# A change to a kernel

A Trainium2 kernel in raw Bass. Each change is traced through the code before it is run; then its result is given, and at the end why.

## The inputs

From the reference program:

~~~python
kernel_name = 'mk_rec_standalone_d1_rec_r8_511c1a'
~~~

The reference program's inputs, by name, type and shape:

~~~text
r_x_dense: float32 [512, 13]
r_x_sparse: int32 [512, 26]
L0_rec_emb_tables: float32 [26, 6250, 64]
L0_rec_w1: float32 [2002, 2002]
L0_rec_b1: float32 [2002]
L0_rec_w2: float32 [2002, 1]
L0_rec_b2: float32 [1]
~~~

## The kernel

This version passes the check below.

~~~python
from contextlib import ExitStack
import concourse.bass as bass
from concourse import mybir
ALU = mybir.AluOpType
ACT = mybir.ActivationFunctionType
AX = mybir.AxisListType
F32 = mybir.dt.float32
F32R = mybir.dt.float32r
I32 = mybir.dt.int32
U32 = mybir.dt.uint32
P = 128
BATCH, DENSE, FIELDS, VOCAB, K = 512, 13, 26, 6250, 64
PAIRS = FIELDS * (FIELDS - 1) // 2
HID = DENSE + FIELDS * K + PAIRS
BT = BATCH // P
ZT = FIELDS // 2
ROWS_G = FIELDS * FIELDS
HALF = FIELDS // 2
BLOCK_A = [9, 9, 7]
INNER = [n * HALF for n in BLOCK_A]
IT = len(BLOCK_A)
NT = ZT + IT
INNER_AT = [0, 0, DENSE]
ONES_AT = DENSE + INNER[-1]
KROWS = [P] * ZT + INNER[:-1] + [ONES_AT + 1]
CHUNKS = [[(0, 502), (502, 500)], [(1002, 500), (1502, 500)]]
HALF_AT = [0, 1002]
HALF_W = [1002, 1000]
HW = max(HALF_W)
RAW = 5
HL = 5
GROUPS = P // 4
PER_BANK = 4
ROUNDS = GROUPS // PER_BANK
AUX = 6
LEAD = 3
WARM = 20
PACED = 8
FETCH = 14
PIECES = ([(0, t, h) for t in range(ZT) for h in (0, 1)]
          + [(0, t, h) for h in (1, 0) for t in range(ZT, NT)]
          + [(1, t, 1) for t in range(NT)] + [(2, t, 0) for t in range(NT)])
PIECE = {key: n for n, key in enumerate(PIECES)}
CELLS = {(0, 0): {0: 0, 1: 4}, (0, 1): {0: 2},
         (1, 1): {1: 0, 2: 2, 3: 4},
         (2, 0): {2: 0, 3: 2}}
RINGED = [n for n, (ph, t, h) in enumerate(PIECES) if t < ZT]
def products(ph, t):
    return [("product", PIECE[ph, t, h], bt) for h in ((0, 1) if ph == 0 else (2 - ph,)) for bt in CELLS[ph, h]]
def inner_products(ph, h, bt):
    return [("product", PIECE[ph, t, h], bt) for t in range(ZT, NT)]
def mixed(a, b):
    out = []
    for n in range(max(len(a), len(b))):
        out += a[n:n + 1] + b[n:n + 1]
    return out
def make_steps():
    def gram(bt):
        return [("gram", bt, rnd) for rnd in range(ROUNDS)]
    todo = [("transpose", 0, 0)]
    for t in range(ZT - 1):
        p = products(0, t)
        todo += p[:1] + [("transpose", 0, t + 1)] + p[1:]
    p = products(0, ZT - 1)
    g = gram(0) + [("bounce", 0)] + gram(1) + [("bounce", 1)]
    w = [("split", n, (q,)) for n in IN_HALVES for q in (0, 1)]
    todo += [("constants",)] + g[:4] + p[:1] + g[4:7] + w[:1] + g[7:10] + w[1:2] + g[10:11] + w[2:3] + p[1:2]
    todo += g[11:13] + w[3:] + g[13:15] + [("inner", 0)] + g[15:] + p[2:]
    todo += inner_products(0, 1, 0)
    todo += mixed(inner_products(0, 0, 0), [("inner", 1), ("transpose", 1, 0)])
    todo += mixed(inner_products(0, 0, 1), [("transpose", 1, t) for t in (1, 2, 3)])
    for t in range(ZT - 4):
        p = products(1, t)
        todo += p[:-1] + [("transpose", 1, t + 4)] + p[-1:]
    p = [s for t in range(ZT - 4, ZT) for s in products(1, t)]
    for bt in (2, 3):
        g = gram(bt)
        for n in range(0, ROUNDS, 2):
            todo += [p.pop(0)] + g[n:n + 2]
        todo += [("bounce", bt)]
    todo += p[:4] + [("inner", 2)] + p[4:]
    todo += inner_products(1, 1, 1) + inner_products(1, 1, 2)[:1] + [("inner", 3)]
    todo += inner_products(1, 1, 2)[1:] + inner_products(1, 1, 3)
    todo += [s for t in range(ZT) for s in products(2, t)] + inner_products(2, 0, 2) + inner_products(2, 0, 3)
    steps, begun, split, loaded = [], 1 - LEAD, 0, 0
    left = [len(CELLS[ph, h]) for ph, t, h in PIECES]
    done = []
    for step in todo:
        if step[0] == "product":
            begun = max(begun, step[1])
        while True:
            if split in IN_HALVES and ("split", split, (1,)) in done:
                split += 1
            elif (split < min(begun + LEAD, len(PIECES) - 1) + 1 and (split < HL or left[split - HL] == 0)
                    and (split not in IN_HALVES or ("split", split, (1,)) in done)
                    and (split not in RINGED or RINGED.index(split) < loaded)):
                steps += [("split", split, (0, 1))]
                split += 1
            elif (loaded < len(RINGED) and RINGED[loaded] <= begun + FETCH
                  and (loaded < RAW or RINGED[loaded - RAW] < split)):
                steps.append(("load", loaded))
                loaded += 1
            else:
                break
        steps.append(step)
        if step[0] == "product":
            left[step[1]] -= 1
        done.append(step)
    return steps
IN_HALVES = [PIECE[0, t, 1] for t in (ZT, ZT + 1)]
STEPS = make_steps()
PRODUCTS = [s[1:] for s in STEPS if s[0] == "product"]
TRANSPOSES = [s[1:] for s in STEPS if s[0] == "transpose"]
W_SPLITS = [s for s in STEPS if s[0] == "split"]
SPLITS = [s for s in STEPS if s[0] in ("transpose", "inner")]
GRAMS = [s[1:] for s in STEPS if s[0] == "gram"]
AUX_USES = [[s for s in STEPS if s[0] in ("transpose", "gram") and s[2] % 2 == b] for b in range(2)]
COMPLETE = {}
for _k, (_n, _bt) in enumerate(PRODUCTS):
    if PIECES[_n][1] == NT - 1:
        COMPLETE[_k] = (PIECES[_n][0], CELLS[PIECES[_n][0], PIECES[_n][2]][_bt])
DRAINS = list(COMPLETE.values())
def split_count(bt, t):
    return SPLITS.index(("transpose", bt // 2, t) if t < ZT else ("inner", bt)) + 1
def w_split_count(n):
    return max(k for k, s in enumerate(W_SPLITS) if s[1] == n) + 1
def split_columns(n, qs):
    h = PIECES[n][2]
    return slice(CHUNKS[h][qs[0]][0] - HALF_AT[h], sum(CHUNKS[h][qs[-1]]) - HALF_AT[h])
def transposed_count(pair, t):
    return TRANSPOSES.index((pair, t)) + 1
def gram_count(bt, rnd):
    return GRAMS.index((bt, rnd)) + 1
def products_through(n):
    return max(k for k, p in enumerate(PRODUCTS) if p[0] == n) + 1
def build(nc, x_dense, x_sparse, emb, w1, b1, w2, b2, w_rows, out, gram_dram):
    with ExitStack() as ctx:
        def sb(name, shape, dt):
            return ctx.enter_context(nc.sbuf_tensor(name, shape, dt))
        def sem(name):
            return ctx.enter_context(nc.semaphore(name))
        x_idx = sb("x_idx", [P, BT, FIELDS], I32)
        field_base = sb("field_base", [P, BT, FIELDS], I32)
        wrap = sb("wrap", [P, BT, FIELDS], F32)
        wrapped = sb("wrapped", [P, BT, FIELDS], F32)
        row_idx = sb("row_idx", [P, BT, FIELDS], U32)
        w_row_idx = sb("w_row_idx", [P, IT], U32)
        dense = sb("dense", [P, BT, DENSE], F32)
        ones = sb("ones", [P, P], F32)
        ident = sb("ident", [P, P], F32)
        E = sb("E", [P, ZT, 2, 2, K], F32)
        ET = sb("ET", [P, GROUPS, 4, 32], F32)
        G = sb("G", [P, FIELDS, P], F32)
        x_in = sb("x_in", [P, BT, IT, P], F32)
        x_hi = sb("x_hi", [P, NT, BATCH], F32R)
        x_lo = sb("x_lo", [P, NT, BATCH], F32R)
        w_raw = sb("w_raw", [P, RAW, HW], F32)
        w_in = sb("w_in", [P, IT, HID], F32)
        w_hi = sb("w_hi", [P, HL, HW], F32R)
        w_lo = sb("w_lo", [P, HL, HW], F32R)
        w2_all = sb("w2_all", [P, HID], F32)
        b2_all = sb("b2_all", [P, 1], F32)
        parts = sb("parts", [P, BT, 4], F32)
        logit = sb("logit", [P, BT], F32)
        result = sb("result", [P, BT], F32)
        bank = [ctx.enter_context(nc.psum_tensor(f"bank{n}", [P, 512], F32)) for n in range(8)]
        idx_landed = sem("idx_landed")
        base_ready = sem("base_ready")
        idx_step = sem("idx_step")
        idx_ready = sem("idx_ready")
        w_row_idx_landed = sem("w_row_idx_landed")
        bias_landed = sem("bias_landed")
        consts_landed = sem("consts_landed")
        dense_landed = sem("dense_landed")
        ones_ready = sem("ones_ready")
        ident_ready = sem("ident_ready")
        et_pad_ready = sem("et_pad_ready")
        ones_row_ready = sem("ones_row_ready")
        w_in_landed = sem("w_in_landed")
        e_landed = [[sem(f"e_landed{t}_{r}") for r in range(2)] for t in range(ZT)]
        w_landed = [sem(f"w_landed{n}") for n in range(RAW)]
        dense_transposed = sem("dense_transposed")
        dense_copied = sem("dense_copied")
        e_transposed = sem("e_transposed")
        et0_ready = sem("et0_ready")
        et1_ready = sem("et1_ready")
        x_hi_ready = sem("x_hi_ready")
        x_split = sem("x_split")
        w_hi_ready = sem("w_hi_ready")
        w_split = sem("w_split")
        products_done = sem("products_done")
        cell_done = sem("cell_done")
        drained = sem("drained")
        gram_done = sem("gram_done")
        g_copied_act = sem("g_copied_act")
        g_copied_dve = sem("g_copied_dve")
        g_stored = sem("g_stored")
        x_in_landed = [sem(f"x_in_landed{bt}") for bt in range(BT)]
        logit_ready = sem("logit_ready")
        result_ready = sem("result_ready")
        out_stored = sem("out_stored")
        emb_rows = emb.rearrange("f v k -> (f v) k")
        z_rows = w1[DENSE:DENSE + FIELDS * K, :].rearrange("(t p) n -> t p n", p=P)
        def w_source(n):
            ph, t, h = PIECES[n]
            if t < ZT:
                return w_raw[0:P, RINGED.index(n) % RAW, 0:HALF_W[h]]
            return w_in[0:KROWS[t], t - ZT, HALF_AT[h]:HALF_AT[h] + HALF_W[h]]
        def w_parts(n):
            ph, t, h = PIECES[n]
            return (w_hi[0:KROWS[t], n % HL, 0:HALF_W[h]], w_lo[0:KROWS[t], n % HL, 0:HALF_W[h]])
        def x_parts(pair, t):
            b = slice(2 * pair * P, (2 * pair + 2) * P)
            return x_hi[:, t, b], x_lo[:, t, b]
        INNER_PARTS = [(KROWS[ZT], slice(0, IT - 1)), (KROWS[NT - 1], slice(IT - 1, IT))]
        def x_inner_parts(bt, rows, tiles):
            b = slice(bt * P, (bt + 1) * P)
            return [x[0:rows, ZT + tiles.start:ZT + tiles.stop, b] for x in (x_hi, x_lo)]
        def et_view(src, r, f):
            return src[64 * f:64 * f + 64, r * P:(r + 1) * P].rearrange("k (s g) -> k s g", s=4)
        def et_place(r, t, f):
            return ET[64 * r:64 * r + 64, :, :, 2 * t + f].rearrange("k g s -> k s g")
        def gram_view(src, s):
            v = src[32 * s:32 * s + FIELDS, 0:PER_BANK * 4 * FIELDS]
            return v.rearrange("i (g s j) -> i g s j", g=PER_BANK, s=4)[:, :, s, :]
        def gram_place(r, s, rnd):
            v = G[32 * r:32 * r + FIELDS, :, 32 * s + PER_BANK * rnd:32 * s + PER_BANK * (rnd + 1)]
            return v.rearrange("i j g -> i g j")
        block = ctx.enter_context(nc.Block())
        @block.sync
        def _(sp):
            sp.dma_start(x_idx[:], x_sparse.rearrange("(p t) f -> p t f", t=BT)).then_inc(idx_landed, 16)
            for step in STEPS:
                if step[0] == "load":
                    m = step[1]
                    ph, t, h = PIECES[RINGED[m]]
                    if 3 <= m < PACED:
                        sp.wait_ge(e_landed[(m - 3) // 2][(m - 3) % 2], 32)
                    if m >= RAW:
                        sp.wait_ge(w_split, w_split_count(RINGED[m - RAW]))
                    sp.dma_start(w_source(RINGED[m]), z_rows[t, :, HALF_AT[h]:HALF_AT[h] + HALF_W[h]])\
                      .then_inc(w_landed[m % RAW], 16)
                    if m == 2 * RAW:
                        sp.dma_start(w_in[ONES_AT:ONES_AT + 1, IT - 1, :], b1.rearrange("(a n) -> a n", a=1))\
                          .then_inc(bias_landed, 16)
                if step[0] == "constants":
                    sp.dma_start(w2_all[:], w2.rearrange("n o -> (o n)").partition_broadcast(P))\
                      .then_inc(consts_landed, 16)
                    sp.dma_start(b2_all[:], b2.partition_broadcast(P)).then_inc(consts_landed, 16)
                if step[0] == "bounce":
                    bt = step[1]
                    r = bt % 2
                    sp.wait_ge(g_copied_act, gram_count(bt, ROUNDS - 1))
                    sp.wait_ge(g_copied_dve, gram_count(bt, ROUNDS - 1))
                    sp.dma_start(gram_dram[bt].rearrange("(i j) b -> i j b", i=FIELDS), G[32 * r:32 * r + FIELDS])\
                      .then_inc(g_stored, 16)
                    sp.wait_ge(g_stored, 16 * (bt + 1))
                    if bt == 0:
                        sp.wait_ge(ones_row_ready, 1)
                    a0 = 0
                    for m, n in enumerate(BLOCK_A):
                        flat = gram_dram[bt, (FIELDS + 1) * a0:(FIELDS + 1) * (a0 + n), :]
                        sp.dma_start(x_in[INNER_AT[m]:INNER_AT[m] + INNER[m], bt, m, :],
                                     flat.rearrange("(a d) b -> a d b", a=n)[:, 1:1 + HALF, :])\
                          .then_inc(x_in_landed[bt], 16)
                        a0 += n
            sp.wait_ge(result_ready, 1)
            sp.dma_start(out.rearrange("(p t) o -> p (t o)", t=BT), result[:]).then_inc(out_stored, 16)
            sp.wait_ge(out_stored, 16)
        @block.gpsimd
        def _(pool):
            nc.gpsimd.iota(field_base[:], [[0, BT], [VOCAB, FIELDS]], base=0, channel_multiplier=0)\
              .then_inc(base_ready, 1)
            nc.gpsimd.memset(ones[:], 1.0).then_inc(ones_ready, 1)
            nc.gpsimd.memset(ET[:, :, :, FIELDS:32], 0.0).then_inc(et_pad_ready, 1)
            pool.wait_ge(ones_ready, 1)
            nc.gpsimd.affine_select(out=ident[:], in_=ones[:], compare_op=ALU.is_equal, fill=0.0, base=0,
                                    pattern=[[-1, P]], channel_multiplier=1).then_inc(ident_ready, 1)
            pool.wait_ge(idx_ready, 1)
            for pair in range(2):
                for t in range(ZT):
                    if pair == 1:
                        pool.wait_ge(e_transposed, transposed_count(0, t))
                    for r in range(2):
                        for f in range(2):
                            at = row_idx[:, 2 * pair + r, 2 * t + f:2 * t + f + 1]
                            nc.gpsimd.indirect_dma_start(
                                out=E[:, t, r, f, :], out_offset=None, in_=emb_rows,
                                in_offset=bass.IndirectOffsetOnAxis(ap=at, axis=0)).then_inc(e_landed[t][r], 16)
                if pair == 0:
                    pool.wait_ge(w_row_idx_landed, 16)
                    for m in range(IT):
                        n = INNER_AT[m] + INNER[m]
                        nc.gpsimd.indirect_dma_start(
                            out=w_in[0:n, m, :], out_offset=None, in_=w1,
                            in_offset=bass.IndirectOffsetOnAxis(ap=w_row_idx[0:n, m:m + 1], axis=0))\
                          .then_inc(w_in_landed, 16)
        @block.scalar
        def _(act):
            act.dma_start(dense[:], x_dense.rearrange("(p t) d -> p t d", t=BT))\
               .then_inc(dense_landed, 16)
            act.dma_start(w_row_idx[:], w_rows).then_inc(w_row_idx_landed, 16)
            act.wait_ge(dense_transposed, 1)
            nc.scalar.copy(x_in[0:DENSE, :, IT - 1, :],
                           bank[AUX][0:DENSE, :].rearrange("p (a b) -> p a b", a=BT)).then_inc(dense_copied, 1)
            for step in STEPS:
                if step[0] == "split":
                    n, qs = step[1:]
                    if PIECES[n][1] < ZT:
                        m = RINGED.index(n)
                        act.wait_ge(w_landed[m % RAW], 16 * (m // RAW + 1))
                    else:
                        act.wait_ge(w_in_landed, 16 * IT)
                        act.wait_ge(bias_landed, 16)
                    if n >= HL:
                        act.wait_ge(products_done, products_through(n - HL))
                    cols = split_columns(n, qs)
                    nc.scalar.copy(w_parts(n)[0][:, cols], w_source(n)[:, cols]).then_inc(w_hi_ready, 1)
                if step[0] == "transpose":
                    pair, t = step[1:]
                    src = bank[AUX + t % 2]
                    act.wait_ge(e_transposed, transposed_count(pair, t))
                    nc.scalar.copy(x_parts(pair, t)[0], src[:, 0:2 * P]).then_inc(x_hi_ready, 1)
                    if pair == 1:
                        act.wait_ge(gram_done, gram_count(1, ROUNDS - 1))
                    for r in ((0,), (0, 1))[pair]:
                        for f in range(2):
                            last = nc.scalar.copy(et_place(r, t, f), et_view(src, r, f))
                    last.then_inc(et0_ready, 1)
                if step[0] == "gram":
                    bt, rnd = step[1:]
                    act.wait_ge(gram_done, gram_count(bt, rnd))
                    if bt >= 2:
                        act.wait_ge(g_stored, 16 * (bt - 1))
                    for s in (0, 1):
                        last = nc.scalar.copy(gram_place(bt % 2, s, rnd), gram_view(bank[AUX + rnd % 2], s))
                    last.then_inc(g_copied_act, 1)
                if step[0] == "inner":
                    bt = step[1]
                    act.wait_ge(x_in_landed[bt], 16 * IT)
                    if bt == 0:
                        act.wait_ge(dense_copied, 1)
                        act.wait_ge(ones_row_ready, 1)
                    for rows, tiles in INNER_PARTS:
                        last = nc.scalar.copy(x_inner_parts(bt, rows, tiles)[0], x_in[0:rows, bt, tiles, :])
                    last.then_inc(x_hi_ready, 1)
            act.wait_ge(logit_ready, 1)
            act.wait_ge(consts_landed, 32)
            nc.scalar.activation(result[:], logit[:], ACT.Sigmoid, bias=b2_all[:, 0:1]).then_inc(result_ready, 1)
        @block.vector
        def _(dve):
            dve.wait_ge(idx_landed, 16)
            nc.vector.tensor_scalar(wrap[:], x_idx[:], 0.0, float(VOCAB), ALU.is_lt, ALU.mult).then_inc(idx_step, 1)
            dve.wait_ge(idx_step, 1)
            nc.vector.scalar_tensor_tensor(out=wrapped[:], in0=x_idx[:], scalar=float(VOCAB - 1), in1=wrap[:],
                                           op0=ALU.min, op1=ALU.add).then_inc(idx_step, 1)
            dve.wait_ge(idx_step, 2)
            dve.wait_ge(base_ready, 1)
            nc.vector.scalar_tensor_tensor(out=row_idx[:], in0=wrapped[:], scalar=0.0, in1=field_base[:],
                                           op0=ALU.max, op1=ALU.add).then_inc(idx_ready, 1)
            nc.vector.memset(x_in[96:ONES_AT + 1, :, IT - 1, :], 1.0).then_inc(ones_row_ready, 1)
            for step in STEPS:
                if step[0] == "split":
                    n, qs = step[1:]
                    dve.wait_ge(w_hi_ready, W_SPLITS.index(step) + 1)
                    cols = split_columns(n, qs)
                    hi, lo = [w[:, cols] for w in w_parts(n)]
                    nc.vector.tensor_tensor(lo, w_source(n)[:, cols], hi.bitcast(F32), ALU.subtract).then_inc(w_split, 1)
                if step[0] == "transpose":
                    pair, t = step[1:]
                    dve.wait_ge(x_hi_ready, SPLITS.index(step) + 1)
                    dve.wait_ge(et0_ready, transposed_count(pair, t))
                    hi, lo = x_parts(pair, t)
                    nc.vector.tensor_tensor(lo, bank[AUX + t % 2][:, 0:2 * P], hi.bitcast(F32), ALU.subtract)\
                      .then_inc(x_split, 1)
                    if pair == 0:
                        for f in range(2):
                            last = nc.vector.tensor_copy(et_place(1, t, f), et_view(bank[AUX + t % 2], 1, f))
                        last.then_inc(et1_ready, 1)
                if step[0] == "gram":
                    bt, rnd = step[1:]
                    dve.wait_ge(gram_done, gram_count(bt, rnd))
                    if bt >= 2:
                        dve.wait_ge(g_stored, 16 * (bt - 1))
                    for s in (2, 3):
                        last = nc.vector.tensor_copy(gram_place(bt % 2, s, rnd), gram_view(bank[AUX + rnd % 2], s))
                    last.then_inc(g_copied_dve, 1)
                if step[0] == "inner":
                    bt = step[1]
                    dve.wait_ge(x_hi_ready, SPLITS.index(step) + 1)
                    for rows, tiles in INNER_PARTS:
                        hi, lo = x_inner_parts(bt, rows, tiles)
                        last = nc.vector.tensor_tensor(lo, x_in[0:rows, bt, tiles, :], hi.bitcast(F32), ALU.subtract)
                    last.then_inc(x_split, 1)
                if step[0] == "product" and PIECES[step[1]][1] == NT - 1:
                    n, bt = step[1:]
                    ph, t, h = PIECES[n]
                    if (ph, CELLS[ph, h][bt]) == DRAINS[0]:
                        dve.wait_ge(consts_landed, 32)
                    for q, (at, width) in enumerate(CHUNKS[h]):
                        if q == 0:
                            dve.wait_ge(cell_done, DRAINS.index((ph, CELLS[ph, h][bt])) + 1)
                        else:
                            dve.wait_ge(products_done, PRODUCTS.index((n, bt)) + 1)
                        cell = bank[CELLS[ph, h][bt] + q][:, 0:width]
                        nc.vector.scalar_tensor_tensor(
                            out=cell, in0=cell, scalar=0.0, in1=w2_all[:, at:at + width], op0=ALU.max,
                            op1=ALU.mult, accum_out=parts[:, bt, 2 * h + q:2 * h + q + 1]).then_inc(drained, 1)
            dve.wait_ge(drained, 2 * len(DRAINS))
            nc.vector.tensor_reduce(logit[:], parts[:], AX.X, ALU.add).then_inc(logit_ready, 1)
        @block.tensor
        def _(pe):
            pe.wait_ge(ident_ready, 1)
            pe.wait_ge(dense_landed, 16)
            for bt in range(BT):
                last = nc.tensor.transpose(bank[AUX][0:DENSE, bt * P:(bt + 1) * P], dense[:, bt, :], ident[:])
            last.then_inc(dense_transposed, 1)
            for n in range(WARM):
                nc.tensor.matmul(bank[0][:, 0:P], ident[:], ones[:], start=True, stop=True)
            def wait_aux(step):
                uses = AUX_USES[step[2] % 2]
                n = uses.index(step)
                if n == 0:
                    if step[2] % 2 == 0:
                        pe.wait_ge(dense_copied, 1)
                elif uses[n - 1][0] == "transpose":
                    pair, t = uses[n - 1][1:]
                    if pair == 0:
                        pe.wait_ge(et1_ready, transposed_count(pair, t))
                    else:
                        pe.wait_ge(x_split, split_count(2 * pair, t))
                else:
                    pe.wait_ge(g_copied_act, gram_count(*uses[n - 1][1:]))
                    pe.wait_ge(g_copied_dve, gram_count(*uses[n - 1][1:]))
            for step in STEPS:
                if step[0] == "transpose":
                    pair, t = step[1:]
                    wait_aux(step)
                    for r in range(2):
                        pe.wait_ge(e_landed[t][r], 32 * (pair + 1))
                        last = nc.tensor.transpose(bank[AUX + t % 2][:, r * P:(r + 1) * P],
                                                   E[:, t, r, :, :].rearrange("p f k -> p (f k)"), ident[:])
                    last.then_inc(e_transposed, 1)
                if step[0] == "gram":
                    bt, rnd = step[1:]
                    r = bt % 2
                    wait_aux(step)
                    if rnd == 0:
                        if bt == 1:
                            pe.wait_ge(et1_ready, ZT)
                        else:
                            pe.wait_ge(et0_ready, ZT * (bt // 2 + 1))
                        if bt == 0:
                            pe.wait_ge(et_pad_ready, 1)
                    for q in range(PER_BANK):
                        e = ET[64 * r:64 * r + 64, PER_BANK * rnd + q]
                        last = nc.tensor.matmul(
                            bank[AUX + rnd % 2][:, q * 4 * FIELDS:(q + 1) * 4 * FIELDS],
                            e.rearrange("k s f -> k (s f)"), e[:, :, 0:FIELDS], start=True, stop=True)
                    last.then_inc(gram_done, 1)
                if step[0] == "product":
                    n, bt = step[1:]
                    ph, t, h = PIECES[n]
                    b0 = CELLS[ph, h][bt]
                    pe.wait_ge(w_split, w_split_count(n))
                    pe.wait_ge(x_split, split_count(bt, t))
                    if t == 0 and ph > 0:
                        pe.wait_ge(drained, 2 * (DRAINS.index((ph - 1, b0)) + 1))
                    hi, lo = w_parts(n)
                    xh = x_hi[0:KROWS[t], t, bt * P:(bt + 1) * P]
                    xl = x_lo[0:KROWS[t], t, bt * P:(bt + 1) * P]
                    for q, (at, width) in enumerate(CHUNKS[h]):
                        for m, (x, w) in enumerate(((xh, hi), (xh, lo), (xl, hi))):
                            cols = slice(at - HALF_AT[h], at - HALF_AT[h] + width)
                            last = nc.tensor.matmul(bank[b0 + q][:, 0:width], x, w[:, cols],
                                                    start=(t == 0 and m == 0), stop=(t == NT - 1 and m == 2))
                        if q == 0 and t == NT - 1:
                            last.then_inc(cell_done, 1)
                    last.then_inc(products_done, 1)
def kernel(r_x_dense, r_x_sparse, L0_rec_emb_tables, L0_rec_w1, L0_rec_b1, L0_rec_w2, L0_rec_b2):
    import numpy as np
    import concourse.bacc as bacc
    from concourse.bass_utils import run_bass_kernel_spmd
    triu = {}
    for i in range(FIELDS):
        for j in range(i + 1, FIELDS):
            triu[i, j] = DENSE + FIELDS * K + len(triu)
    w_rows = np.zeros((P, IT), np.uint32)
    w_rows[0:DENSE, IT - 1] = np.arange(DENSE)
    a0 = 0
    for m, n in enumerate(BLOCK_A):
        for a in range(n):
            for d in range(HALF):
                i, j = divmod((FIELDS + 1) * (a0 + a) + d + 1, FIELDS)
                w_rows[INNER_AT[m] + a * HALF + d, m] = triu[min(i, j), max(i, j)]
        a0 += n
    arrays = {
        "x_dense": np.ascontiguousarray(r_x_dense), "x_sparse": np.ascontiguousarray(r_x_sparse),
        "emb": np.ascontiguousarray(L0_rec_emb_tables), "w1": np.ascontiguousarray(L0_rec_w1),
        "b1": np.ascontiguousarray(L0_rec_b1), "w2": np.ascontiguousarray(L0_rec_w2),
        "b2": np.ascontiguousarray(L0_rec_b2), "w_rows": w_rows,
    }
    nc = bacc.Bacc("TRN2", target_bir_lowering=False, num_devices=1)
    args = [nc.dram_tensor(name, a.shape, mybir.dt.from_np(a.dtype), kind="ExternalInput").ap()
            for name, a in arrays.items()]
    out = nc.dram_tensor("out", (BATCH, 1), F32, kind="ExternalOutput").ap()
    gram_dram = nc.dram_tensor("gram_dram", (BT, ROWS_G, P), F32, kind="Internal").ap()
    build(nc, *args, out, gram_dram)
    return run_bass_kernel_spmd(nc, [arrays], core_ids=[0]).results[0]["out"]
~~~

## The check

Each version is built for the chip and then run in the instruction-level simulator with its race detector on. The run must end, and the outputs must be finite and agree with the reference within bounds. A version can fail by a data race, a semaphore race, a deadlock, NaN or inf, wrong values, a read of memory that it has not written, or a refusal by the build. The simulator fills memory that was never written with NaN and refuses most reads of bytes that still belong to an earlier tile.

## Change 1, to the kernel above

~~~diff
--- before.py
+++ after.py
@@ -57,21 +57,24 @@
 def make_steps():
     def gram(bt):
         return [("gram", bt, rnd) for rnd in range(ROUNDS)]
-    todo = [("transpose", 0, 0)]
-    for t in range(ZT - 1):
-        p = products(0, t)
-        todo += p[:1] + [("transpose", 0, t + 1)] + p[1:]
-    p = products(0, ZT - 1)
+    def first(t, h, bt):
+        return ("product", PIECE[0, t, h], bt)
+    todo = [("transpose", 0, 0), first(0, 0, 0), first(0, 1, 0), ("transpose", 0, 1), ("transpose", 1, 0)]
+    for t in range(1, ZT - 1):
+        todo += [first(t, 0, 0), ("transpose", 0, t + 1), first(t - 1, 0, 1), ("transpose", 1, t), first(t, 1, 0)]
+    t = ZT - 1
+    p = [first(t, 0, 0), first(t - 1, 0, 1), first(t, 1, 0), first(t, 0, 1)]
     g = gram(0) + [("bounce", 0)] + gram(1) + [("bounce", 1)]
     w = [("split", n, (q,)) for n in IN_HALVES for q in (0, 1)]
-    todo += [("constants",)] + g[:4] + p[:1] + g[4:7] + w[:1] + g[7:10] + w[1:2] + g[10:11] + w[2:3] + p[1:2]
-    todo += g[11:13] + w[3:] + g[13:15] + [("inner", 0)] + g[15:] + p[2:]
+    todo += [("constants",)] + p[:1] + g[:4] + [("transpose", 1, t)] + p[1:2] + g[4:7] + w[:1] + g[7:10] + w[1:2]
+    todo += g[10:11] + w[2:3] + p[2:3] + g[11:13] + w[3:] + g[13:15] + [("inner", 0)] + g[15:] + p[3:]
     todo += inner_products(0, 1, 0)
-    todo += mixed(inner_products(0, 0, 0), [("inner", 1), ("transpose", 1, 0)])
-    todo += mixed(inner_products(0, 0, 1), [("transpose", 1, t) for t in (1, 2, 3)])
+    todo += mixed(inner_products(0, 0, 0), [("inner", 1), ("transpose", 2, 0), ("transpose", 3, 0)])
+    for t in (1, 2, 3):
+        todo += inner_products(0, 0, 1)[t - 1:t] + [("transpose", 2, t), ("transpose", 3, t)]
     for t in range(ZT - 4):
         p = products(1, t)
-        todo += p[:-1] + [("transpose", 1, t + 4)] + p[-1:]
+        todo += p[:1] + [("transpose", 2, t + 4)] + p[1:2] + [("transpose", 3, t + 4)] + p[2:]
     p = [s for t in range(ZT - 4, ZT) for s in products(1, t)]
     for bt in (2, 3):
         g = gram(bt)
@@ -114,21 +117,28 @@
 W_SPLITS = [s for s in STEPS if s[0] == "split"]
 SPLITS = [s for s in STEPS if s[0] in ("transpose", "inner")]
 GRAMS = [s[1:] for s in STEPS if s[0] == "gram"]
-AUX_USES = [[s for s in STEPS if s[0] in ("transpose", "gram") and s[2] % 2 == b] for b in range(2)]
+GATHERS = TRANSPOSES
+AUX_USES = [s for s in STEPS if s[0] in ("transpose", "gram")]
 COMPLETE = {}
 for _k, (_n, _bt) in enumerate(PRODUCTS):
     if PIECES[_n][1] == NT - 1:
         COMPLETE[_k] = (PIECES[_n][0], CELLS[PIECES[_n][0], PIECES[_n][2]][_bt])
 DRAINS = list(COMPLETE.values())
 def split_count(bt, t):
-    return SPLITS.index(("transpose", bt // 2, t) if t < ZT else ("inner", bt)) + 1
+    return SPLITS.index(("transpose", bt, t) if t < ZT else ("inner", bt)) + 1
 def w_split_count(n):
     return max(k for k, s in enumerate(W_SPLITS) if s[1] == n) + 1
 def split_columns(n, qs):
     h = PIECES[n][2]
     return slice(CHUNKS[h][qs[0]][0] - HALF_AT[h], sum(CHUNKS[h][qs[-1]]) - HALF_AT[h])
-def transposed_count(pair, t):
-    return TRANSPOSES.index((pair, t)) + 1
+def transposed_count(bt, t):
+    return TRANSPOSES.index((bt, t)) + 1
+def et_count(bt, t):
+    by_dve = [s for s in TRANSPOSES if s[0] == 1]
+    by_act = [s for s in TRANSPOSES if s[0] != 1]
+    return (by_dve if bt == 1 else by_act).index((bt, t)) + 1
+def aux(step):
+    return AUX + AUX_USES.index(step) % 2
 def gram_count(bt, rnd):
     return GRAMS.index((bt, rnd)) + 1
 def products_through(n):
@@ -182,8 +192,8 @@
         dense_transposed = sem("dense_transposed")
         dense_copied = sem("dense_copied")
         e_transposed = sem("e_transposed")
-        et0_ready = sem("et0_ready")
-        et1_ready = sem("et1_ready")
+        et_ready_act = sem("et_ready_act")
+        et_ready_dve = sem("et_ready_dve")
         x_hi_ready = sem("x_hi_ready")
         x_split = sem("x_split")
         w_hi_ready = sem("w_hi_ready")
@@ -209,15 +219,15 @@
         def w_parts(n):
             ph, t, h = PIECES[n]
             return (w_hi[0:KROWS[t], n % HL, 0:HALF_W[h]], w_lo[0:KROWS[t], n % HL, 0:HALF_W[h]])
-        def x_parts(pair, t):
-            b = slice(2 * pair * P, (2 * pair + 2) * P)
+        def x_parts(bt, t):
+            b = slice(bt * P, (bt + 1) * P)
             return x_hi[:, t, b], x_lo[:, t, b]
         INNER_PARTS = [(KROWS[ZT], slice(0, IT - 1)), (KROWS[NT - 1], slice(IT - 1, IT))]
         def x_inner_parts(bt, rows, tiles):
             b = slice(bt * P, (bt + 1) * P)
             return [x[0:rows, ZT + tiles.start:ZT + tiles.stop, b] for x in (x_hi, x_lo)]
-        def et_view(src, r, f):
-            return src[64 * f:64 * f + 64, r * P:(r + 1) * P].rearrange("k (s g) -> k s g", s=4)
+        def et_view(src, f):
+            return src[64 * f:64 * f + 64, 0:P].rearrange("k (s g) -> k s g", s=4)
         def et_place(r, t, f):
             return ET[64 * r:64 * r + 64, :, :, 2 * t + f].rearrange("k g s -> k s g")
         def gram_view(src, s):
@@ -235,7 +245,8 @@
                     m = step[1]
                     ph, t, h = PIECES[RINGED[m]]
                     if 3 <= m < PACED:
-                        sp.wait_ge(e_landed[(m - 3) // 2][(m - 3) % 2], 32)
+                        r, z = GATHERS[m - 3]
+                        sp.wait_ge(e_landed[z][r], 32)
                     if m >= RAW:
                         sp.wait_ge(w_split, w_split_count(RINGED[m - RAW]))
                     sp.dma_start(w_source(RINGED[m]), z_rows[t, :, HALF_AT[h]:HALF_AT[h] + HALF_W[h]])\
@@ -277,17 +288,15 @@
             nc.gpsimd.affine_select(out=ident[:], in_=ones[:], compare_op=ALU.is_equal, fill=0.0, base=0,
                                     pattern=[[-1, P]], channel_multiplier=1).then_inc(ident_ready, 1)
             pool.wait_ge(idx_ready, 1)
-            for pair in range(2):
-                for t in range(ZT):
-                    if pair == 1:
-                        pool.wait_ge(e_transposed, transposed_count(0, t))
-                    for r in range(2):
-                        for f in range(2):
-                            at = row_idx[:, 2 * pair + r, 2 * t + f:2 * t + f + 1]
-                            nc.gpsimd.indirect_dma_start(
-                                out=E[:, t, r, f, :], out_offset=None, in_=emb_rows,
-                                in_offset=bass.IndirectOffsetOnAxis(ap=at, axis=0)).then_inc(e_landed[t][r], 16)
-                if pair == 0:
+            for k, (bt, t) in enumerate(GATHERS):
+                if bt >= 2:
+                    pool.wait_ge(e_transposed, transposed_count(bt - 2, t))
+                for f in range(2):
+                    at = row_idx[:, bt, 2 * t + f:2 * t + f + 1]
+                    nc.gpsimd.indirect_dma_start(
+                        out=E[:, t, bt % 2, f, :], out_offset=None, in_=emb_rows,
+                        in_offset=bass.IndirectOffsetOnAxis(ap=at, axis=0)).then_inc(e_landed[t][bt % 2], 16)
+                if k == 2 * ZT - 1:
                     pool.wait_ge(w_row_idx_landed, 16)
                     for m in range(IT):
                         n = INNER_AT[m] + INNER[m]
@@ -317,23 +326,23 @@
                     cols = split_columns(n, qs)
                     nc.scalar.copy(w_parts(n)[0][:, cols], w_source(n)[:, cols]).then_inc(w_hi_ready, 1)
                 if step[0] == "transpose":
-                    pair, t = step[1:]
-                    src = bank[AUX + t % 2]
-                    act.wait_ge(e_transposed, transposed_count(pair, t))
-                    nc.scalar.copy(x_parts(pair, t)[0], src[:, 0:2 * P]).then_inc(x_hi_ready, 1)
-                    if pair == 1:
-                        act.wait_ge(gram_done, gram_count(1, ROUNDS - 1))
-                    for r in ((0,), (0, 1))[pair]:
+                    bt, t = step[1:]
+                    src = bank[aux(step)]
+                    act.wait_ge(e_transposed, transposed_count(bt, t))
+                    nc.scalar.copy(x_parts(bt, t)[0], src[:, 0:P]).then_inc(x_hi_ready, 1)
+                    if bt != 1:
+                        if bt >= 2:
+                            act.wait_ge(gram_done, gram_count(bt - 2, ROUNDS - 1))
                         for f in range(2):
-                            last = nc.scalar.copy(et_place(r, t, f), et_view(src, r, f))
-                    last.then_inc(et0_ready, 1)
+                            last = nc.scalar.copy(et_place(bt % 2, t, f), et_view(src, f))
+                        last.then_inc(et_ready_act, 1)
                 if step[0] == "gram":
                     bt, rnd = step[1:]
                     act.wait_ge(gram_done, gram_count(bt, rnd))
                     if bt >= 2:
                         act.wait_ge(g_stored, 16 * (bt - 1))
                     for s in (0, 1):
-                        last = nc.scalar.copy(gram_place(bt % 2, s, rnd), gram_view(bank[AUX + rnd % 2], s))
+                        last = nc.scalar.copy(gram_place(bt % 2, s, rnd), gram_view(bank[aux(step)], s))
                     last.then_inc(g_copied_act, 1)
                 if step[0] == "inner":
                     bt = step[1]
@@ -367,23 +376,24 @@
                     hi, lo = [w[:, cols] for w in w_parts(n)]
                     nc.vector.tensor_tensor(lo, w_source(n)[:, cols], hi.bitcast(F32), ALU.subtract).then_inc(w_split, 1)
                 if step[0] == "transpose":
-                    pair, t = step[1:]
+                    bt, t = step[1:]
+                    src = bank[aux(step)]
                     dve.wait_ge(x_hi_ready, SPLITS.index(step) + 1)
-                    dve.wait_ge(et0_ready, transposed_count(pair, t))
-                    hi, lo = x_parts(pair, t)
-                    nc.vector.tensor_tensor(lo, bank[AUX + t % 2][:, 0:2 * P], hi.bitcast(F32), ALU.subtract)\
-                      .then_inc(x_split, 1)
-                    if pair == 0:
+                    if bt != 1:
+                        dve.wait_ge(et_ready_act, et_count(bt, t))
+                    hi, lo = x_parts(bt, t)
+                    nc.vector.tensor_tensor(lo, src[:, 0:P], hi.bitcast(F32), ALU.subtract).then_inc(x_split, 1)
+                    if bt == 1:
                         for f in range(2):
-                            last = nc.vector.tensor_copy(et_place(1, t, f), et_view(bank[AUX + t % 2], 1, f))
-                        last.then_inc(et1_ready, 1)
+                            last = nc.vector.tensor_copy(et_place(1, t, f), et_view(src, f))
+                        last.then_inc(et_ready_dve, 1)
                 if step[0] == "gram":
                     bt, rnd = step[1:]
                     dve.wait_ge(gram_done, gram_count(bt, rnd))
                     if bt >= 2:
                         dve.wait_ge(g_stored, 16 * (bt - 1))
                     for s in (2, 3):
-                        last = nc.vector.tensor_copy(gram_place(bt % 2, s, rnd), gram_view(bank[AUX + rnd % 2], s))
+                        last = nc.vector.tensor_copy(gram_place(bt % 2, s, rnd), gram_view(bank[aux(step)], s))
                     last.then_inc(g_copied_dve, 1)
                 if step[0] == "inner":
                     bt = step[1]
@@ -418,44 +428,38 @@
             for n in range(WARM):
                 nc.tensor.matmul(bank[0][:, 0:P], ident[:], ones[:], start=True, stop=True)
             def wait_aux(step):
-                uses = AUX_USES[step[2] % 2]
-                n = uses.index(step)
-                if n == 0:
-                    if step[2] % 2 == 0:
-                        pe.wait_ge(dense_copied, 1)
-                elif uses[n - 1][0] == "transpose":
-                    pair, t = uses[n - 1][1:]
-                    if pair == 0:
-                        pe.wait_ge(et1_ready, transposed_count(pair, t))
-                    else:
-                        pe.wait_ge(x_split, split_count(2 * pair, t))
+                n = AUX_USES.index(step) - 2
+                if n == -2:
+                    pe.wait_ge(dense_copied, 1)
+                if n < 0:
+                    return
+                kind, bt, k = AUX_USES[n]
+                if kind == "gram":
+                    pe.wait_ge(g_copied_act, gram_count(bt, k))
+                    pe.wait_ge(g_copied_dve, gram_count(bt, k))
+                elif bt == 1:
+                    pe.wait_ge(et_ready_dve, et_count(bt, k))
                 else:
-                    pe.wait_ge(g_copied_act, gram_count(*uses[n - 1][1:]))
-                    pe.wait_ge(g_copied_dve, gram_count(*uses[n - 1][1:]))
+                    pe.wait_ge(x_split, split_count(bt, k))
             for step in STEPS:
                 if step[0] == "transpose":
-                    pair, t = step[1:]
+                    bt, t = step[1:]
+                    pe.wait_ge(e_landed[t][bt % 2], 32 * (bt // 2 + 1))
                     wait_aux(step)
-                    for r in range(2):
-                        pe.wait_ge(e_landed[t][r], 32 * (pair + 1))
-                        last = nc.tensor.transpose(bank[AUX + t % 2][:, r * P:(r + 1) * P],
-                                                   E[:, t, r, :, :].rearrange("p f k -> p (f k)"), ident[:])
-                    last.then_inc(e_transposed, 1)
+                    nc.tensor.transpose(bank[aux(step)][:, 0:P], E[:, t, bt % 2, :, :].rearrange("p f k -> p (f k)"),
+                                        ident[:]).then_inc(e_transposed, 1)
                 if step[0] == "gram":
                     bt, rnd = step[1:]
                     r = bt % 2
                     wait_aux(step)
                     if rnd == 0:
-                        if bt == 1:
-                            pe.wait_ge(et1_ready, ZT)
-                        else:
-                            pe.wait_ge(et0_ready, ZT * (bt // 2 + 1))
+                        pe.wait_ge(et_ready_dve if bt == 1 else et_ready_act, et_count(bt, ZT - 1))
                         if bt == 0:
                             pe.wait_ge(et_pad_ready, 1)
                     for q in range(PER_BANK):
                         e = ET[64 * r:64 * r + 64, PER_BANK * rnd + q]
                         last = nc.tensor.matmul(
-                            bank[AUX + rnd % 2][:, q * 4 * FIELDS:(q + 1) * 4 * FIELDS],
+                            bank[aux(step)][:, q * 4 * FIELDS:(q + 1) * 4 * FIELDS],
                             e.rearrange("k s f -> k (s f)"), e[:, :, 0:FIELDS], start=True, stop=True)
                     last.then_inc(gram_done, 1)
                 if step[0] == "product":
~~~

### Trace

1. Hunks in order.
- `make_steps`: transposes become `("transpose", bt, t)`, one per batch tile. Batch tile 1 products trail by one t, and the transposes for batch tiles 2 and 3 are spread out.
- Tables: `GATHERS`, a single `AUX_USES`, `split_count`, `transposed_count`, `et_count`, `aux`.
- Semaphores `et0_ready`/`et1_ready` become `et_ready_act`/`et_ready_dve`.
- `x_parts` covers 128 columns; `et_view` reads bank columns 0:128.
- SP: paced loads 3..7 wait on `e_landed[z][r]`.
- Pool: gathers follow `GATHERS`; `w_in` gathers come after k == 25.
- ACT, DVE and PE: transpose and gram steps use `bank[aux(step)]`; `wait_aux` looks two uses back.

2. Transpose order: (0,0),(0,1),(1,0),(0,2),(1,1),(0,3),(1,2)... At t=11 come (0,12),(1,11); then (1,12) after `g[:4]`. That is 13+13 = 26 entries, so k = 25 is (1,12) and `k == 2 * ZT - 1` holds there. Next are (2,0),(3,0), then t=1,2,3 for both, then `t + 4` for t in 0..8, giving 4..12. All 52 exist.

3. Product set of phase 0. (t,0,0) and (t,1,0) run t=0..11 in the lists and 12 in `p`. (t-1,0,1) gives 0..10, then `p[1]` = (11,0,1) and `p[3]` = (12,0,1). Each cell sees t ascending, so `start=(t == 0 and m == 0)` opens each bank first. Each product follows its transpose: (0,0,1) comes after (1,0), (11,0,1) after (1,11), (12,0,1) after (1,12). In phase 1, product t follows the transposes up to t+3.

4. Does the weight ring still move? Piece 2t+h is (0,t,h). Product (t,0,0) needs split 2t, gated by `left[2t-5] == 0`, piece (t-3,1), finished. Product (t,1,0) needs split 2t+1, gated by piece (t-2,0), whose last product (t-2,0,1) stands in trip t-1. Middle trip t=5: split 11 needs piece 6 = (3,0), finished in trip 4. At t=11, split 25 needs piece 20, freed by (10,0,1), and `begun` = 22 allows 25.

5. The explicit half splits bypass the `left` test. `IN_HALVES` = [26, 27]. Splits of 26 wait on `products_through(21)`, product (10,1,0), long past. Splits of 27 wait on `products_through(22)`, whose last product is (11,0,1) = `p[1:2]`. `w[2:3]` comes after it in `todo`, so ACT waits only on an earlier step. Split 28 (piece 23) needs both halves of 27 and `begun` 25, available once `p[2:3]` and `w[3:]` have run. Split 29 needs piece 24, which closes with `p[3]` before the inner products. No cycle arises here.

6. Can gram(1) start before its data? It waits `et_count(1, 12)` = 13 on `et_ready_dve`. Transpose (1,12) sits after four grams and before `g[9]`. gram(0) waits 13 on `et_ready_act`: by then exactly the thirteen bt=0 transposes. For bt 2 and 3, `by_act` has 13 + 26 entries; (2,12) is 38 and (3,12) is 39. ACT increments once per bt != 1 transpose in that same order, so each count matches.

7. Rewriting ET: batch tile 2 overwrites partitions 0:64, batch tile 3 partitions 64:128. ACT waits `gram_count(bt - 2, ROUNDS - 1)`, 8 or 16, which is the last reader. For bt=3 the old bytes came from DVE; PE saw `et_ready_dve` at 13 before gram(1), so the overwrite is ordered through `gram_done`. DVE writing 64:128 for (1,12) while gram(0) reads partitions 0:64 touches disjoint bytes. The pad columns 26:32 are never rewritten and `et_pad_ready` is waited for at bt 0.

8. Aux banks. Use 0 goes to bank 6 behind `dense_copied`; use 1 goes to bank 7, where nothing was written earlier. Use 2, (1,0) in bank 6, waits for use 0 (0,0): `x_split` at 1. DVE's subtract follows `et_ready_act`, so ACT's three reads have finished. Use 4, (1,1), again in bank 6, waits for use 2 (1,0), `et_ready_dve` at 1: the copies are DVE's last reads and themselves sit behind `x_hi_ready`, covering ACT's read. A gram predecessor waits both `g_copied_*`. The mixed case, (1,12) after four grams, is taken by the `kind` branch. Each step's three engines compute the same `aux(step)`, and the step tuples are unique.

9. Do ACT and DVE meet in one bank and quadrant? For bt != 1 DVE waits `et_ready_act` first. For bt == 1 ACT only does the hi copy, and DVE waits `x_hi_ready`. Grams split quadrants 0,1 against 2,3 through `gram_view`. The Trainium skill's PSUM page says different quadrants of one bank run clean.

10. E slots `[t, bt % 2]`: the gather for (2,t) waits the transposition of (0,t), (3,t) that of (1,t). Two DMAs share `e_landed[t][bt % 2]`, and the waits are for the full 32 then 64. The DMA page says that only a DMA's full 16 means its data landed, which for two is the full sum. The second pair is issued only after PE's transpose, which itself passed 32, so no increment fills in early. SP's pacing uses `GATHERS[0..4]` = (0,0),(0,1),(1,0),(0,2),(1,1), unpacked `r, z`, all with r < 2; thresholds of 32 are met by gathers with no prior wait.

11. Deadlock over pool: the first 26 gathers wait for nothing in the step stream, then `w_in` is gathered, then waits begin on earlier transposes. SP's bounce waits on copies of earlier grams, and its loads wait for splits already emitted (`RINGED[loaded - RAW] < split`). ACT's ("inner", 0) needs bounce 0, which is earlier. Every wait points backward in STEPS or along PE → ACT → DVE in one step; for bt == 1 there is no ACT ET wait to starve.

12. Counts on `x_hi_ready` and `x_split`: one increment per SPLITS entry on each engine, 52 + 4. `split_count` uses the same tuples. `x_parts` writes [128,128] slices, and four batch tiles fill 512 columns, so every byte a product reads is written. Shapes: `et_view` gives [64,4,32], equal to `et_place`. No leftover use of `et0_ready`, `et1_ready` or `pair` remains; `last` is assigned before use in each branch.

13. Drains: the order (0,2),(0,0),(0,4) and the later ones is untouched, and bank reuse in phase 1 still waits `drained`. The riskiest new accesses are the PE writes to the alternating aux bank after a mixed predecessor, closed by the branch ending in `pe.wait_ge(x_split, split_count(bt, k))`, and the ET rewrite, closed by `gram_count(bt - 2, ROUNDS - 1)`. No fault was found; a pass is expected.

Verdict before the run: it passes the check (chance of passing: 92 in 100).

### Result

The version passed the check.

## Why change 1 passed

A near version failed with a data race:

~~~text
PsumBankConflict: PSUM bank conflict (core 0): DVE READ(bank6) and the earlier Activation READ(bank6) both use PSUM bank 6, partitions 0-31, and nothing orders them: the earlier instruction is Activation instruction #7 and engine DVE is only synchronized with Activation instructions through #6.
Prior Instruction I-560 : ACT TensorCopy out=[dt.float32@ET_set:[[4096, 64], [32, 4], [128, 32]]] in=[dt.float32@bank6_set:[[512, 64], [1, 128]]] 
Current Instruction I-1113 : DVE TensorTensor wait:S[x_hi_ready]>=1 out=[dt.float32r@x_lo_set:[[8192, 128], [1, 128]]] in=[dt.float32@bank6_set:[[512, 128], [1, 128]], dt.float32@x_hi_set:[[8192, 128], [1, 128]]] op=AluOpType.subtract  update:S[x_split]++1
~~~

From that version to this one:

~~~diff
--- before.py
+++ after.py
@@ -246,6 +246,6 @@
                     ph, t, h = PIECES[RINGED[m]]
                     if 3 <= m < PACED:
-                        bt, t = GATHERS[m - 3]
-                        sp.wait_ge(e_landed[t][bt], 32)
+                        r, z = GATHERS[m - 3]
+                        sp.wait_ge(e_landed[z][r], 32)
                     if m >= RAW:
                         sp.wait_ge(w_split, w_split_count(RINGED[m - RAW]))
@@ -380,4 +380,6 @@
                     src = bank[aux(step)]
                     dve.wait_ge(x_hi_ready, SPLITS.index(step) + 1)
+                    if bt != 1:
+                        dve.wait_ge(et_ready_act, et_count(bt, t))
                     hi, lo = x_parts(bt, t)
                     nc.vector.tensor_tensor(lo, src[:, 0:P], hi.bitcast(F32), ALU.subtract).then_inc(x_split, 1)
@@ -436,7 +438,8 @@
                     pe.wait_ge(g_copied_act, gram_count(bt, k))
                     pe.wait_ge(g_copied_dve, gram_count(bt, k))
+                elif bt == 1:
+                    pe.wait_ge(et_ready_dve, et_count(bt, k))
                 else:
                     pe.wait_ge(x_split, split_count(bt, k))
-                    pe.wait_ge(et_ready_dve if bt == 1 else et_ready_act, et_count(bt, k))
             for step in STEPS:
                 if step[0] == "transpose":
~~~

The easiest break is a transpose with `bt != 1`, where two engines read one aux bank. ACT copies `src[:, 0:P]` to `x_hi` and raises `x_hi_ready`, then reads the same bank twice more for `et_place(bt % 2, t, f)` before raising `et_ready_act`. DVE reads that bank for the `lo` subtract. `x_hi_ready` covers only ACT's first read. `dve.wait_ge(et_ready_act, et_count(bt, t))` covers the other two.

The near version lacked that line in the DVE block. Its message names I-560, an ACT copy from bank6 into ET, against I-1113, DVE's subtract, which waits only `x_hi_ready>=1`. Both are reads of bank 6 in partitions 0-31, and DVE was synchronized through ACT instruction #6 while the ET copy is #7. The deciding rule is in the message and the Trainium skill's PSUM page: two engines may not use one bank and quadrant unordered, even for reads.

With `bt == 1`, ACT makes only the `x_hi` copy, so `x_hi_ready` suffices. Reuse then follows: PE waits `x_split` for `bt != 1`, which now implies ACT has finished, and `et_ready_dve` for `bt == 1`. In the kernel before the change, `dve.wait_ge(et0_ready, transposed_count(pair, t))` gave the same protection.

On a chip. No chip run of this version is shown, and a pass in the simulator leaves that open.

The trace in hindsight. The forecast was right. Step 9 decided it: for `bt != 1` DVE waits `et_ready_act` first. Step 8 supplied the count, ACT's three reads of the bank. Step 13 ranks other accesses as riskiest, though the near version broke at the pair closed in step 9.

Step 10 is false in "met by gathers with no prior wait": `pool.wait_ge(idx_ready, 1)` stands before all of them. It is harmless, since `idx_ready` depends on SP's first DMA, issued before any load. The recounts hold: 26 early gather entries, 52 transposes, 56 `x_split` increments, `et_count` 38 and 39, thresholds 8 and 16. The pass settles, for the simulator, the ring-order and deadlock doubts of steps 4, 5 and 11.

To carry over. When per-tile work on a shared PSUM bank is redivided between ACT and DVE, list every read each engine makes of the bank and, for each quadrant that both read, check that the other engine's wait covers the last one: a semaphore raised after the first of several reads does not order the later ones.
